# A change to a kernel

A Trainium2 kernel in raw Bass. Each change is traced through the code before it is run; then its result is given, and at the end why.

## The inputs

From the reference program:

~~~python
kernel_name = 'mk_macaron_d2_jaxref_r4_87f14c'
~~~

The reference program's inputs, by name, type and shape:

~~~text
L0_attn_x: float32 [4, 1024, 256]
L0_attn_W_qkv: float32 [768, 256]
L0_attn_W_o: float32 [256, 256]
L0_ffn_W_router: float32 [256, 4]
L0_ffn_W1: float32 [4, 256, 1024]
L0_ffn_b1: float32 [4, 1024]
L0_ffn_Wo: float32 [1024, 256]
L0_ffn_bo: float32 [256]
L0_ffn_ln_gamma: float32 [256]
L0_ffn_ln_beta: float32 [256]
L1_attn_Wqkv: float32 [256, 768]
L1_attn_bqkv: float32 [768]
L1_attn_gamma_q: float32 [256]
L1_attn_beta_q: float32 [256]
L1_attn_gamma_k: float32 [256]
L1_attn_beta_k: float32 [256]
L1_attn_Wo: float32 [256, 256]
L1_attn_bo: float32 [256]
L1_ffn_w_gate: float32 [704, 256]
L1_ffn_w_up: float32 [704, 256]
L1_ffn_w_down: float32 [256, 704]
~~~

## The kernel

This version passes the check below. Parts that the changes do not touch are left out, as marked.

~~~python
import math
from contextlib import ExitStack
from dataclasses import dataclass
import concourse.bass as bass
from concourse import mybir
F32 = mybir.dt.float32
BF16 = mybir.dt.bfloat16
I32 = mybir.dt.int32
U32 = mybir.dt.uint32
ALU = mybir.AluOpType
ACT = mybir.ActivationFunctionType
AX = mybir.AxisListType
P = 128
BATCH, SEQ, D = 4, 1024, 256
TOKENS = BATCH * SEQ
TILES = TOKENS // P
# ... lines 17 to 25 left out
FI = 704
KF = -(-FI // P)
# ... lines 28 to 90 left out
def reuse(eng, sem, t, per=1, back=2):
    if not isinstance(t, int) or t >= back:
        eng.wait_ge(sem, (t - back + 1) * per)
# ... lines 94 to 113 left out
        self.whole, self.at = whole, 0
# ... lines 115 to 140 left out
def setup_phase(nc, st, sem):
    made = sem("setup_made")
    with nc.Block() as block:
        @block.sync
        def _(sp):
            x = st.x_in.rearrange("(t p) d -> p t d", p=P)
            sp.dma_start(st.X[:, 0:4, :], x[:, 0:4, :]).then_inc(st.x_loaded[0], 16)
            sp.dma_start(st.w_router[:], st.router_in.rearrange("(k p) e -> p k e", p=P)).then_inc(st.router_loaded, 16)
        @block.gpsimd
        def _(pool):
            pool.memset(st.ident[:], 0.0).then_inc(made, 1)
# ... lines 152 to 188 left out
def route(nc, st, sem, tag, ctx, plan, psT, psY, psA, psL, psFirst, psT2, area=None, room=None, ahead=0):
# ... lines 190 to 216 left out
    group_sum, before = sb("group_sum", [P, EXPERTS]), two("before", [P, EXPERTS])
# ... lines 218 to 234 left out
    def sync(sp):
# ... lines 236 to 239 left out
        for q in range(1, 8):
            sp.dma_start(st.X[:, q * 4:q * 4 + 4, :], x[:, q * 4:q * 4 + 4, :]).then_inc(st.x_loaded[q], 16)
            if q == 2:
# ... lines 243 to 245 left out
                for row, src in ((st.bo_moe, st.bo_in), (st.gamma, st.gamma_in), (st.beta, st.beta_in)):
                    sp.dma_start(row[:], src.partition_broadcast(P)).then_inc(st.rows_loaded, 16)
# ... lines 248 to 252 left out
    def vector(dve):
# ... lines 254 to 257 left out
        def join(t, p):
# ... lines 259 to 261 left out
            dve.tensor_tensor(st.X[:, t, :], projected_in(t)[:, 0:D], st.X[:, t, :], ALU.add).then_inc(joined, 1)
        def measure(t, p):
# ... lines 264 to 281 left out
        def norm(t, p):
            i = t // G % 2
            dve.wait_ge(rooted, t // G + 1)
            for j in range(G):
                normalize(dve, XN[:, t + j, :], st.X[:, t + j, :], moments[i][:, j, :], rstd[i][:, j:j + 1]).then_inc(normed, 1)
# ... lines 287 to 323 left out
    def scalar(act):
        def evacuate(t, p):
            act.wait_ge(turned, t + 1)
            reuse(act, logit, t)
            act.activation(xnT[p % 2].rearrange("p k q -> p (k q)"), turned_in(t)[:, 0:D],
                           ACT.Copy).then_inc(evacuated, 1)
        def evacuate_y(t, p):
# ... lines 331 to 334 left out
            act.activation(yT[p % 2].rearrange("p k q -> p (k q)"), psY[:, 0:D], ACT.Copy).then_inc(yevac, 1)
# ... lines 336 to 351 left out
    def tensor(pe):
# ... lines 353 to 374 left out
        def router(t, p):
            pe.wait_ge(evacuated, t + 1)
# ... lines 377 to 385 left out
        def count_up(t, p):
# ... lines 387 to 391 left out
            mm = pe.matmul(ranks_in, st.upper_bf[:], oh.rearrange("p j e -> p (j e)"), start=True, stop=False,
                           skip_group_check=True)
# ... lines 394 to 398 left out
            if g > 0:
                mm = pe.matmul(ranks_in.rearrange("p (j e) -> p j e", e=EXPERTS), st.ones[:],
                               before[g % 2][:].unsqueeze(1).broadcast_to([P, G, EXPERTS]), start=False, stop=True,
                               skip_group_check=True)
# ... lines 403 to 456 left out
    def last_order_tensor(pe):
        def count(t, p):
            pe.wait_ge(choice, CHOICE * NG)
            if after_attention:
                pe.wait_ge(joined, TILES - ahead)
# ... lines 462 to 474 left out
        def list_slots(t, p):
            pe.wait_ge(table2, MARKED2)
            for column, column1, at in ((st.expert_col, st.expert_col, 0), (row2, row1, P)):
                pe.matmul(psA[0:1, at:at + SLOTS], column[:], is_slot2[:], start=True, stop=False, skip_group_check=True)
                pe.matmul(psA[0:1, at:at + SLOTS], column1[0:FQ, :], is_slot1[0:FQ, :], start=False, stop=True,
                          skip_group_check=True)
# ... lines 481 to 539 left out
    def weights_vector(dve):
        def take_b1(t, p):
            dve.wait_ge(b1_turned, 1)
            dve.tensor_copy(st.b1T[:], psY[:, 0:EXPERTS * KI]).then_inc(halved, 1)
# ... lines 544 to 569 left out
def experts(nc, st, sem, tag, ctx, r, psT, psH, psY, fp4=None, ring=TILES, w1=None, room=None, room_xr=None):
    names = "turned evacuated up set_bias gelu down out rooted normed scaled rowed arrived joined".split()
    (turned, evacuated, up, set_bias, gelu, down, out, rooted, normed, scaled, rowed, arrived, joined) = (sem(tag + n) for n in names)
# ... lines 573 to 599 left out
    def row(sp, t):
# ... lines 601 to 605 left out
    def sync(sp):
        def load(t, p):
# ... lines 608 to 616 left out
            sp.dma_start(xs[p][:], st.sorted_x[bass.ds(row(sp, t), P), :]).then_inc(x_in[p], 16)
# ... lines 618 to 621 left out
        def load_residual(t, p):
            reuse(sp, out, t, OUT)
            sp.dma_start(xr[p][:], st.sorted_x[bass.ds(row(sp, t), P), :]).then_inc(r_in[p], 16)
# ... lines 625 to 628 left out
    def tensor(pe):
# ... lines 630 to 641 left out
        def up_proj(t, p, half):
            if half == 0:
                pe.wait_ge(evacuated, t + 1)
# ... lines 645 to 653 left out
        def down_proj(t, p, half):
# ... lines 655 to 663 left out
            if half == UP - 1:
                mm.then_inc(down, 1)
        return [(0, turn), (1, lambda t, p: up_proj(t, p, 0)), (1.25, lambda t, p: up_proj(t, p, 1)),
                (2.5, lambda t, p: down_proj(t, p, 0)), (2.75, lambda t, p: down_proj(t, p, 1))]
    def scalar(act):
        def evacuate(t, p):
            act.wait_ge(turned, t + 1)
            reuse(act, up, t, UP)
            act.activation(xsT[p][:].rearrange("p k q -> p (k q)"), psT[:, 0:D],
                           ACT.Copy).then_inc(evacuated, 1)
# ... lines 674 to 684 left out
        return [(0, evacuate), (1.5, activate)]
    def vector(dve):
# ... lines 687 to 695 left out
        def finish(t, p):
            c = chain.at(t)
            dve.wait_ge(r_in[p], 8 * (t - p) + 16)
            dve.wait_ge(down, t + 1)
            reuse(dve, scaled, t, SCALE)
            reuse(dve, rooted, t)
            c.link(dve.tensor_tensor(y[p][:], psY[:, 0:D], xr[p][:], ALU.add))
# ... lines 703 to 705 left out
        def norm(t, p):
# ... lines 707 to 714 left out
        each = lambda a: a.unsqueeze(1).broadcast_to([P, TILES, EXPERTS])
        begun, number = st.begun[:, 0], st.begun[:, 1]
        region = each(st.region_f[:, 0, :])
        def find_latest(t, p):
# ... lines 719 to 723 left out
            for e in range(EXPERTS):
                c.done(dve.tensor_tensor_scan(st.latest[:, e, 1:], st.ones[:, 0:TILES], number[:, :, e], 0.0, ALU.mult, ALU.max))
# ... lines 726 to 739 left out
        def add_slots(t, p):
# ... lines 741 to 745 left out
            c.link(dve.tensor_tensor(gap, st.latest[:, :, 0:TILES].rearrange("p e t -> p t e"), begun, ALU.subtract))
            c.done(dve.scalar_tensor_tensor(out=old, in0=gap, scalar=float(P), in1=old, op0=ALU.mult, op1=ALU.add))
        def pick_new(t, p):
# ... lines 749 to 754 left out
            c.link(dve.tensor_tensor(gap, st.place[:].unsqueeze(2).broadcast_to([P, TILES, EXPERTS]), gap, ALU.is_gt))
            c.link(dve.tensor_tensor(new, new, gap, ALU.mult))
            c.done(dve.tensor_tensor(old, old, new, ALU.add))
        def place_results(t, p):
# ... lines 759 to 763 left out
            c.link(dve.tensor_reduce(rows[:], old, AX.X, ALU.add))
# ... lines 765 to 768 left out
        return ([(3, finish), (0, take_bias)] + [(0, quantize_weights)] * (fp4 is not None) +
                [(r.done_at + 1 + i, part, SLOTS) for i, part in enumerate(places)] +
                [(3.75, norm)] + [(3.75, set_spare_rows, SLOTS)] * (fp4 is None))
    def gpsimd(pool):
# ... lines 773 to 777 left out
        def scale(t, p):
# ... lines 779 to 782 left out
            if not isinstance(t, int) or t >= 2:
# ... lines 784 to 811 left out
    ends.evacuated, ends.gelu, ends.finished = (evacuated, SLOTS), (gelu, UP * SLOTS), (out, OUT * SLOTS)
# ... lines 813 to 829 left out
def score_queries(pe, st, out, sq, sk, piece):
    qt, c, n, h0, heads = piece
    diagonal = c * 512 + n == (qt + 1) * P and not hidden_by_vector(piece)
    for i in range(heads):
        mm = pe.matmul(out[:, i * n:(i + 1) * n], sq[0:SROWS, h0 + i, qt * P:(qt + 1) * P],
                       sk[0:SROWS, h0 + i, c * 512:c * 512 + n], start=i == 0, stop=not diagonal, skip_group_check=True)
    if diagonal:
        at = out[:, 0:heads * n].rearrange("p (h k) -> p h k", h=heads)[:, :, n - P:n]
        mm = pe.matmul(at, st.ident_bf[:], st.hide_k_after_q[:].unsqueeze(1).broadcast_to([P, heads, P]),
                       start=False, stop=True, skip_group_check=True)
    return mm
def row_maxima(dve, st, scores, piece):
# ... lines 842 to 845 left out
    return dve.tensor_reduce(st.part_max[:, c, h0:h0 + heads, qt],
                             scores[:, 0:heads * n].rearrange("p (h k) -> p h k", h=heads), AX.X, ALU.max)
# ... lines 848 to 858 left out
def queries_keys_values(nc, st, sem, tag, ctx, room_x, room, psT, psQ, psV, psS, arrived, joined, measured_at, free_q, free_s):
    names = "moment rooted normed turned evacuated qk high rest cut v v_out scored reduced hiding".split()
    moment, rooted, normed, turned, evacuated, qk, high, rest, cut, v_ready, v_out, scored, reduced, hiding = (sem(tag + n) for n in names)
    G = 4
    NG = TILES // G
# ... lines 864 to 877 left out
    def normalize_vector(dve):
        chain = Chain(dve, moment, MOMENTS, st.pause[:])
        def measure(t, p):
# ... lines 881 to 885 left out
            tiles = st.X[:, t:t + G, :]
# ... lines 887 to 890 left out
            for j in range(G):
                ins = dve.bn_stats(stats[i][:, j, :], st.X[:, t + j, :])
# ... lines 893 to 899 left out
        def norm(t, p):
            g, i = t // G, t // G % 2
            dve.wait_ge(rooted, g + 1)
            for j in range(G):
                normalize(dve, st.V[:, t + j, :], st.X[:, t + j, :], moments[i][:, j, :],
                          rstd[i][:, j:j + 1]).then_inc(normed, 1)
        return [(measured_at, measure, G), (lambda t: measured_at(t) + 1, norm, G)]
# ... lines 907 to 916 left out
    def vector(dve):
        def take_rest(g, p, c):
# ... lines 919 to 924 left out
            dve.tensor_tensor(remainder[c % 2][:], psQ[n % QBANKS], hi[c][:], ALU.subtract).then_inc(rest, 1)
            dve.wait_ge(rest, 2 * n + 1)
            dve.tensor_copy(mid[c][:], remainder[c % 2][:]).then_inc(rest, 1)
        return chunks(1.2, take_rest)
    def gpsimd(pool):
        def parts(g, p, c):
            n = g * CH + c
            pool.wait_ge(rest, 2 * (n + 1))
# ... lines 933 to 936 left out
    def sync(sp):
        def store(g, p, c):
            sp.wait_ge(cut, g * CH + c + 1)
            side, half = c // KD, c % KD
            for part, src in enumerate((hi, mid, low)):
# ... lines 942 to 956 left out
    def tensor(pe):
        def turn(g, p, j):
            n = g * G + j
            pe.wait_ge(normed, n + 1)
            if n >= 1:
                pe.wait_ge(evacuated, n)
            for k in range(KD):
                mm = pe.transpose(psT[:, k * P:(k + 1) * P], st.V[:, n, k * P:(k + 1) * P], st.ident[:])
            mm.then_inc(turned, 1)
        def project(g, p, c):
            n = g * CH + c
            if c == 0:
                pe.wait_ge(evacuated, (g + 1) * G)
# ... lines 970 to 973 left out
            if n >= QBANKS:
                pe.wait_ge(rest, 2 * (n - QBANKS) + 1)
# ... lines 976 to 986 left out
    def scalar(act):
        def evacuate(g, p, j):
# ... lines 989 to 991 left out
            act.activation(xnT[p][:, :, j * P:(j + 1) * P], psT[:, 0:D].rearrange("p (k q) -> p k q", k=KD),
                           ACT.Copy).then_inc(evacuated, 1)
# ... lines 994 to 1001 left out
        return chunks(0, evacuate) + chunks(1, take)
# ... lines 1003 to 1028 left out
    ends.e_free = [(rest, 2 * (NG * CH - QBANKS + i) + 1) for i in range(QBANKS)]
# ... lines 1030 to 1033 left out
def first_layer_phase(nc, st, sem):
    SCORES_AT, SCORES_PACE = 4.8, 0.11
    with ExitStack() as ctx:
# ... lines 1037 to 1043 left out
        st.gathered = st.va[:].rearrange("p i t h w -> p (i t h w)").rearrange("p (r d) -> p r d", d=D)
        st.maxed = sem("maxed")
# ... lines 1046 to 1050 left out
        q, scores, normalize_vector, normalize_gpsimd, q_ends = queries_keys_values(
            nc, st, sem, "q_", ctx, in_sq, in_pt[1], RT, [RY[:], RA[:], H0[:]], RL, [T, H1, Y], ends.arrived, ends.joined, ends.measured_at,
            ends.gelu, (ends.evacuated, ends.gelu, ends.finished))
        a = attention(nc, st, sem, "a_", ctx, out, q_ends)
        of = lambda part, engine, start, eng: (start, 1, part.n, part.unroll, part.loop, part.engines[engine](eng))
        tiles = lambda stages: (0, 1, TILES, 4, False, stages)
# ... lines 1057 to 1083 left out
def attention(nc, st, sem, tag, ctx, psO, ahead):
    names = "s_filled s_drained e_filled e_drained weighted o_out inverted v_set cleared spared".split()
    (s_filled, s_drained, e_filled, e_drained, weighted, o_out, inverted, v_set, cleared, spared) = (sem(tag + n) for n in names)
# ... lines 1087 to 1100 left out
    S, E = len(s_pieces), len(e_pieces)
    assert S == E
    last_diagonal = [max(j for j, piece in enumerate(e_pieces) if piece[:2] == (kt, kt // HALF)) for kt in range(BT)]
    last_e = [max(j for j, piece in enumerate(e_pieces) if piece[0] == kt) for kt in range(BT)]
# ... lines 1105 to 1140 left out
    def whole():
        for it in range(-1, ITS + 1):
            yield from order(it)
    s_place = {w: n for n, w in enumerate(w for w in whole() if w[0] in ("s", "max", "turn", "turn_y", "project"))}
    o_place = {w: n for n, w in enumerate(w for w in whole() if w[0] == "out")}
# ... lines 1146 to 1174 left out
    def gpsimd(pool):
# ... lines 1176 to 1192 left out
        for it in range(ITS):
            for kt in range(BT):
# ... lines 1195 to 1198 left out
                pool.affine_select(out=hidden, in_=hidden, compare_op=ALU.is_ge, fill=0.0, base=0,
                                   pattern=[[0, HG], [1, P]], channel_multiplier=-1).then_inc(cleared, 1)
    def tensor(pe):
# ... lines 1202 to 1212 left out
        def score_e(it, j):
# ... lines 1214 to 1225 left out
            for i in range(heads):
                mm = pe.matmul(out[:, i * n:(i + 1) * n],
                               sk[it % 3][0:KROW, h0 + i, kt * P:(kt + 1) * P],
                               sq[it % 3][0:KROW, h0 + i, q0:q0 + n],
                               start=i == 0, stop=True, skip_group_check=True)
            mm.then_inc(e_filled, 1)
        def weigh(it, kt):
            pe.wait_ge(e_drained, it * E + last_e[kt] + 1)
            pe.wait_ge(cleared, it * BT + kt + 1)
# ... lines 1235 to 1238 left out
            for c in range(kt // HALF, 2):
                q0 = max(kt * P, c * 512)
                for h in range(HG):
                    mm = pe.matmul(psO[32 * h:32 * h + 32, q0:(c + 1) * 512], va[it % 2][:, kt, h, :],
                                   PT[kt % 2][:, h, q0:(c + 1) * 512], start=kt == 0,
                                   stop=kt == HALF * (c + 1) - 1, skip_group_check=True)
# ... lines 1245 to 1250 left out
        def turn_out(it, c):
            out = free_s(s_place["turn", it, c])
            pe.wait_ge(o_out, o_place["out", it, c] + 1)
            for i in range(HALF):
                mm = pe.transpose(out[:, i * P:(i + 1) * P], ou[:, (c * HALF + i) * P:(c * HALF + i + 1) * P],
                                  st.ident[:])
            mm.then_inc(s_filled, 1)
        def turn_y(it, t):
# ... lines 1259 to 1261 left out
            for k in range(KD):
                mm = pe.transpose(out[:, k * P:(k + 1) * P], st.V[:, t, k * P:(k + 1) * P], st.ident[:])
# ... lines 1264 to 1270 left out
        for kind, it, which in whole():
# ... lines 1272 to 1285 left out
    def vector(dve):
# ... lines 1287 to 1315 left out
        def join(it, t):
            place = s_place["project", it, t]
            dve.wait_ge(s_filled, place + 1)
            dve.tensor_tensor(st.X[:, t, :], psS[place % RING][:, 0:D], st.X[:, t, :], ALU.add).then_inc(s_drained, 1)
        for kind, it, which in whole():
# ... lines 1321 to 1332 left out
    def scalar(act):
# ... lines 1334 to 1355 left out
        for kind, it, which in whole():
# ... lines 1357 to 1363 left out
def quantize(dve, c, x, v, m, scale, inverse):
    blocks = x.shape[1]
    wide = lambda a: a.unsqueeze(2).broadcast_to([P, blocks, BLOCK])
    c.link(dve.tensor_reduce(scale, x, AX.X, ALU.max, apply_absolute_value=True))
# ... lines 1368 to 1374 left out
def divide_by_scale(dve, c, x, v, scale, inverse):
    blocks = x.shape[1]
    c.link(dve.tensor_reduce(scale, x, AX.X, ALU.max, apply_absolute_value=True))
# ... lines 1378 to 1383 left out
class Fp4Weights:
    STEPS = 9
    def __init__(self, nc, st, ctx):
        self.st, self.loaded = st, st.fp4_loaded
        sb = lambda n, s, d=F32: ctx.enter_context(nc.sbuf_tensor("fw_" + n, s, d))
        self.raw = [sb("gate", [P, KF, D]), sb("up", [P, KF, D]), sb("down", [P, KD, KF * P])]
        self.whole, self.rest = FI // P, FI % P
        self.pieces = [(i, r, None) for i in (0, 1) for r in range(KF)]
        self.pieces += [(2, r, c) for r in range(KD) for c in range(KF // KD)]
    def load(self, sp):
        st, raw, whole = self.st, self.raw, self.whole
# ... lines 1395 to 1401 stand in the diff
        self.v, self.m = sb("v", [P, D]), sb("m", [P, D])
        self.scale, self.inverse = sb("scale", [P, D // BLOCK]), sb("inverse", [P, D // BLOCK])
    def source(self, n):
        i, r, c = self.pieces[n]
        return self.raw[i][:, r, :] if i < 2 else self.raw[2][:, r, c * D:(c + 1) * D]
# ... lines 1407 to 1416 stand in the diff
        c = Chain(dve, self.quant, self.STEPS).at(n)
        dve.wait_ge(self.quant, self.STEPS * n)
        blocked = lambda a: a.rearrange("p (b e) -> p b e", e=BLOCK)
        x, vv, mm = blocked(self.source(n)), blocked(self.v[:]), blocked(self.m[:])
        back = quantize(dve, c, x, vv, mm, self.scale[:], self.inverse[:])
        c.link(dve.tensor_tensor(vv, vv, mm, ALU.subtract))
        c.done(dve.tensor_tensor(x, vv, back, ALU.mult))
        c.end()
    def turn(self, pe, n, ps):
        pe.wait_ge(self.quant, self.STEPS * (n + 1))
        src = self.source(n)
        for k in range(KD):
            mm = pe.transpose(ps[:, D + k * P:D + (k + 1) * P], src[:, k * P:(k + 1) * P], self.st.ident[:])
        mm.then_inc(self.turned, 1)
    def put(self, act, n, ps):
        i, r, c = self.pieces[n]
        act.wait_ge(self.turned, n + 1)
        for k in range(KD):
            if i < 2:
                width = min(P, FI - r * P)
                dst = (self.st.w_gate, self.st.w_up)[i][:, k, r * P:r * P + width]
            else:
                width, dst = P, self.st.w_down[:, c * KD + k, r * P:(r + 1) * P]
            act.activation(dst, ps[:, D + k * P:D + k * P + width], ACT.Copy).then_inc(self.out, 1)
class FeedForwardBuffers:
    def __init__(self, nc, st, ctx):
        sb = lambda n, s, d=F32: ctx.enter_context(nc.sbuf_tensor("ff_" + n, s, d))
        XB, HB = D // BLOCK, FI // BLOCK
# ... lines 1445 to 1455 left out
        self.sil = [sb(f"sil{i}", [P, FI]) for i in (0, 1)]
        gate_rows, up_rows, down_rows = st.fp4.raw
        self.hv = [down_rows[:, i, 0:FI] for i in (0, 1)]
        self.hm = [sb(f"hm{i}", [P, FI], BF16) for i in (0, 1)]
        self.hscale = [sb(f"hscale{i}", [P, HB, 2])[:, :, 0] for i in (0, 1)]
        self.hinv = sb("hinv", [P, HB])
        self.hq = [gate_rows[:].rearrange("p r d -> p (r d)")[:, i * KF * P:(i + 1) * KF * P] for i in (0, 1)]
        self.hqT = [up_rows[:].rearrange("p r (a q) -> p (r a) q", q=P)[:, i * KF:(i + 1) * KF, :] for i in (0, 1)]
def feed_forward(st, sem, tag, work, psT, psGate, psUp, psH, psY, ready, free, joined=None, result=None):
    names = ("moment rooted shifted normed normq xdone turned evacuated gated upped silu multiplied hquant hdone "
             "hturned hevac down added padded xmag hmag").split()
    (moment, rooted, shifted, normed, normq, xdone, turned, evacuated, gated, upped, silu, multiplied, hquant, hdone,
     hturned, hevac, down, added, padded, xmag, hmag) = (sem(tag + n) for n in names)
    MOMENTS, NORMQ, XD, HQ, HD2 = 3, 3, 1, 6, 2
    DIVIDED = 4
    XB, HB = D // BLOCK, FI // BLOCK
    written = sem(tag + "written")
    OUT_TILES = 4
# ... lines 1474 to 1479 stand in the diff
            sp.wait_ge(added, t + OUT_TILES)
            sp.dma_start(rows[:, t:t + OUT_TILES, :], st.X[:, t:t + OUT_TILES, :]).then_inc(written, 16)
        sp.wait_ge(written, 16 * (TILES // OUT_TILES))
    def vector(dve):
        moment_chain = Chain(dve, moment, MOMENTS, st.pause[:], tiles=2)
        x_chain = Chain(dve, normq, NORMQ, tiles=2)
        h_chain = Chain(dve, hquant, HQ)
        def pad(t, p):
            if "pad" in free:
                dve.wait_ge(*free["pad"])
            for i in (0, 1):
                dve.memset(hq[i][:, FI:], 0.0).then_inc(padded, 1)
        def measure(t, p):
            c, i = moment_chain.at(t), p // 2
            reuse(dve, normed, t, back=4)
            if isinstance(t, int) and t == 0:
                pad(t, p)
            dve.wait_ge(ready, t + 2)
            if joined:
                pair = st.X[:, bass.ds(t, 2), :]
                dve.tensor_tensor(pair, pair, st.gathered[:, bass.ds(t, 2), :], ALU.add).then_inc(joined, 2)
                dve.wait_ge(joined, t + 2)
            take_moments_of_pair(dve, c, st.X, t, stats[i], moments[i], LN_EPS)
            c.end()
        def divide_x(t, p):
            c, i = x_chain.at(t), p // 2
            dve.wait_ge(normed, t + 2)
            reuse(dve, xdone, t, XD, back=4)
            divide_by_scale(dve, c, blocked(xn[i][:]), blocked(xv[i][:]), xscale[i], xinv[:])
        def round_x(t, p):
# ... lines 1510 to 1514 left out
        def multiply(t, p):
            dve.wait_ge(upped, t + 1)
            dve.wait_ge(silu, t + 1)
            dve.tensor_tensor(psUp[:, 0:FI], psUp[:, 0:FI], sil[p % 2][:], ALU.mult).then_inc(multiplied, 1)
        def divide_h(t, p):
            c, i = h_chain.at(t), p % 2
            dve.wait_ge(multiplied, t + 1)
            reuse(dve, hdone, t, HD2)
            divide_by_scale(dve, c, blocked(psUp[:, 0:FI]), blocked(hv[i]), hscale[i], hinv[:])
        def round_h(t, p):
            c, i = h_chain.at(t), p % 2
            c.n = DIVIDED
            dve.wait_ge(hmag, t + 1)
# ... lines 1528 to 1537 stand in the diff
        def root(t, p):
            i = p // 2
            pool.wait_ge(moment, MOMENTS * (t + 2))
            reuse(pool, normed, t, back=4)
            pool.tensor_tensor(rstd[i][:], moments[i][:, :, 1], st.minus_half[:].broadcast_to([P, 2]),
                               ALU.pow).then_inc(rooted, 2)
            pool.wait_ge(rooted, t + 2)
            pool.tensor_tensor(shift[i][:], moments[i][:, :, 0], rstd[i][:], ALU.mult).then_inc(shifted, 1)
            pool.wait_ge(shifted, t + 1)
            pool.tensor_tensor(shift[i][:], st.zeros[:, 0:2], shift[i][:], ALU.subtract).then_inc(shifted, 1)
        def finish_x(t, p):
            c, i = x_chain.at(t), p // 2
            pool.wait_ge(normq, NORMQ * (t + 2))
            reuse(pool, turned, t, back=4)
# ... lines 1552 to 1555 left out
        def finish_h(t, p):
# ... lines 1557 to 1560 left out
            c.done(pool.tensor_tensor(blocked(hq[i][:, 0:FI]), blocked(hv[i]),
# ... lines 1562 to 1564 left out
    def scalar(act):
        def norm(t, p):
            i = p // 2
            act.wait_ge(shifted, t + 2)
            reuse(act, normq, t, NORMQ, back=4)
            for j in (0, 1):
                act.activation(xn[i][:, j * D:(j + 1) * D], st.X[:, t + j if j else t, :], ACT.Identity,
                               bias=shift[i][:, j:j + 1], scale=rstd[i][:, j:j + 1]).then_inc(normed, 1)
        def size_x(t, p):
            act.wait_ge(normq, NORMQ * t + DIVIDED)
            act.activation(xm[p // 2][:], xv[p // 2][:], ACT.Abs, scale=2.0 ** 22).then_inc(xmag, 2)
        def size_h(t, p):
            act.wait_ge(hquant, HQ * t + DIVIDED)
            act.activation(hm[p % 2][:], hv[p % 2], ACT.Abs, scale=2.0 ** 22).then_inc(hmag, 1)
        def evacuate(t, p):
            act.wait_ge(turned, t + 1)
            reuse(act, upped, t)
            act.activation(xqT[p % 2][:].rearrange("p k q -> p (k q)"), psT[:, 0:D], ACT.Copy).then_inc(evacuated, 1)
        def gate(t, p):
            act.wait_ge(gated, t + 1)
            reuse(act, multiplied, t)
            act.activation(sil[p % 2][:], psGate[:, 0:FI], ACT.Silu).then_inc(silu, 1)
        def evacuate_h(t, p):
# ... lines 1588 to 1594 stand in the diff
                pe.wait_ge(*free[stage])
        def turn(t, p):
# ... lines 1597 to 1602 stand in the diff
        def project(t, p, w, out):
            for a, b in ((0, 512), (512, FI)):
                for k in range(KD):
                    mm = pe.matmul(out[:, a:b], xqT[p % 2][:, k, :], w[:, k, a:b], start=k == 0, stop=k == KD - 1)
            return mm
        def gate_proj(t, p):
            pe.wait_ge(evacuated, t + 1)
            reuse(pe, silu, t, back=1)
            first(t, "gate")
            project(t, p, st.w_gate, psGate).then_inc(gated, 1)
        def up_proj(t, p):
            if not isinstance(t, int) or t >= 1:
                pe.wait_ge(hquant, HQ * (t - 1) + DIVIDED)
            first(t, "up")
            project(t, p, st.w_up, psUp).then_inc(upped, 1)
        def turn_h(t, p):
            pe.wait_ge(hdone, HD2 * (t + 1))
            reuse(pe, hevac, t, back=1)
            first(t, "turn_h")
# ... lines 1622 to 1636 stand in the diff
        (hquant, HQ * (TILES - 1) + DIVIDED), (hevac, TILES), (added, TILES))
    return Part(TILES, 4, True, tensor=tensor, scalar=scalar, vector=vector, gpsimd=gpsimd), write_result, ends
LINEAR_LOADS = 17
def load_linear(sp, st):
    for row, src in ((st.lin_bias[:], st.lin_b_in), (st.lin_gamma[:], st.lin_gk_in),
                     (st.lin_beta[:], st.lin_bk_in), (st.lin_bo[:], st.lin_bo_in)):
        sp.dma_start(row, src.partition_broadcast(P)).then_inc(st.lin_loaded, 16)
    for column, a, src in ((st.lin_gamma_col, 0, st.lin_gq_in), (st.lin_gamma_col, 1, st.lin_gk_in),
# ... lines 1645 to 1655 left out
def linear_attention(nc, st, sem, tag, ctx, w1, gT, psA, psT, psQ, psO, psS, ready, free, joined):
    names = ("moment rooted normed turned evacuated qk_made v_made biased rooted2 scaled affine squared_k kturned "
             "kevac pairs copied cleared weighed updated stated o_out o_turned divided yturned yevac out added "
             "shifted set_v set_s halves").split()
    (moment, rooted, normed, turned, evacuated, qk_made, v_made, biased, rooted2, scaled, affine, squared_k, kturned,
     kevac, pairs, copied, cleared, weighed, updated, stated, o_out, o_turned, divided, yturned, yevac, out, added,
# ... lines 1662 to 1688 left out
    row = sb("row", [P, 1], I32)
# ... lines 1690 to 1698 left out
    def gpsimd(pool):
        def prepare(t, p):
# ... lines 1701 to 1704 left out
            pool.iota(row[:], pattern=[[0, 1]], base=0, channel_multiplier=1).then_inc(halves, 1)
# ... lines 1706 to 1713 left out
        def root(t, p):
            pool.wait_ge(moment, MOMENTS * (t + 2))
            reuse(pool, normed, t, back=4)
            pool.tensor_tensor(rstd[p // 2][:], moments[p // 2][:, :, 1], st.minus_half[:].broadcast_to([P, 2]),
                               ALU.pow).then_inc(rooted, 2)
        def shift(t, p):
            pool.wait_ge(normed, t - p % 2 + 2)
            pool.tensor_tensor(st.X[:, t, :], st.X[:, t, :], st.lin_bo[:], ALU.add).then_inc(shifted, 1)
# ... lines 1722 to 1733 left out
        def select(t, p):
            for rg in range(ROWG):
                pool.wait_ge(copied, ROWG * t + rg + 1)
                a = at[p % 2][:, rg, :].rearrange("p (a q) -> p a q", a=4)
                pool.affine_select(out=a, in_=a, compare_op=ALU.is_ge, fill=0.0, base=0,
                                   pattern=[[0, 4], [1, P]], channel_multiplier=-1).then_inc(cleared, 1)
        return [(0, prepare), (7, select), (6, affine_k), (3, shift), (1, root, 2), (5, root_qk)]
    def vector(dve):
# ... lines 1742 to 1744 left out
        def prepare(t, p):
# ... lines 1746 to 1751 left out
            h.link(dve.tensor_scalar(odd[:], row[:], 4, 1, ALU.logical_shift_right, ALU.bitwise_and))
# ... lines 1753 to 1757 left out
        def measure(t, p):
            c, i = moment_chain.at(t), p // 2
            dve.wait_ge(ready, t + 2)
            reuse(dve, rooted, t, back=4)
            take_moments_of_pair(dve, c, st.X, t, stats[i], moments[i], LN_EPS)
            c.end()
        def norm(t, p):
            i = p // 2
            dve.wait_ge(rooted, t + 2)
            reuse(dve, turned, t, back=3)
            for j in (0, 1):
                normalize(dve, xn[i][:, j, :], st.X[:, t + j if j else t, :], moments[i][:, j, :],
# ... lines 1770 to 1781 left out
        def bias_qkv(t, p):
# ... lines 1783 to 1790 left out
            reuse(dve, updated, t, back=4)
# ... lines 1792 to 1827 left out
        def add(t, p):
            dve.wait_ge(out, t + 1)
            dve.wait_ge(shifted, t + 1)
            dve.tensor_tensor(st.X[:, t, :], psZ[:, 0:D], st.X[:, t, :], ALU.add).then_inc(added, 1)
        return [(8, take_state), (6, scale_qk), (0, measure, 2), (2, norm, 2), (1, prepare), (5, bias_qkv), (8, divide), (9, add)]
    def scalar(act):
        def evacuate(t, p):
            act.wait_ge(turned, t + 1)
            reuse(act, v_made, t)
            act.activation(xnT[p % 2].rearrange("p k q -> p (k q)"), psX[:, 0:D], ACT.Copy).then_inc(evacuated, 1)
        def square(t, p):
# ... lines 1839 to 1842 left out
            for c in range(KD):
                for e in (0, 1):
                    act.activation(halfq[p % 2][:, c, e, :], psT[:, c * P:(c + 1) * P], ACT.Square,
                                   bias=beta_half[:, c, e:e + 1], scale=gamma_half[:, c, e:e + 1]).then_inc(kevac, 1)
            for c in range(KD):
                act.activation(kerT[p % 2][:, c, :], psT[:, D + c * P:D + (c + 1) * P], ACT.Square,
# ... lines 1849 to 1864 left out
        def evacuate_y(t, p):
            act.wait_ge(yturned, t + 1)
            reuse(act, out, t)
            act.activation(yT[p % 2].rearrange("p k q -> p (k q)"), psT[:, 0:D], ACT.Copy).then_inc(yevac, 1)
        return [(8, evacuate_o), (7, lambda t, p: copy_pairs(t, p, (0, 1))), (9, evacuate_y),
                (7, lambda t, p: copy_pairs(t, p, (2, 3))), (4, evacuate), (6, square), (6, square_k)]
    def tensor(pe):
# ... lines 1872 to 1874 left out
        def pair(t, p):
            first(t, "pair")
            pe.wait_ge(kevac, KEVAC * (t + 1))
            pe.wait_ge(evacuated, min(t + 3, TILES))
            pe.wait_ge(biased, BIAS * min(t + 1, TILES - 1) + V_BIASED)
            if t >= 2:
                pe.wait_ge(divided, DIVIDED * (t - 1))
            if t >= 3:
                pe.wait_ge(added, t - 2)
            for c in range(KD):
                for rg in range(ROWG):
                    rows = slice(32 * rg, 32 * rg + 32)
                    mm = pe.matmul(psA[rg][:, c * 2 * P:(c + 1) * 2 * P], kerT[p % 2][rows, c, :],
                                   halfq[p % 2][rows, c, :, :].rearrange("p e q -> p (e q)"), start=c == 0, stop=True,
                                   skip_group_check=True)
            mm.then_inc(pairs, 1)
        def project_qk(t, p):
# ... lines 1892 to 1894 left out
            pe.wait_ge(evacuated, t + 1)
# ... lines 1896 to 1900 left out
        def turn(t, p):
            first(t, "turn")
            pe.wait_ge(normed, t + 1)
            if t >= 1:
                pe.wait_ge(evacuated, t)
            if t >= 3:
                pe.wait_ge(copied, ROWG * (t - 3) + 1)
            for k in range(KD):
                mm = pe.transpose(psX[:, k * P:(k + 1) * P], xn[p // 2][:, p % 2, k * P:(k + 1) * P], st.ident[:])
# ... lines 1910 to 1919 left out
        def out_proj(t, p):
            pe.wait_ge(yevac, t + 1)
            if t >= 1:
                pe.wait_ge(added, t)
            if t + 2 < TILES:
                pe.wait_ge(copied, ROWG * (t + 2) + 4)
            else:
                pe.wait_ge(copied, ROWG * TILES)
# ... lines 1928 to 1930 left out
        def turn_o(t, p):
            pe.wait_ge(o_out, t + 1)
            pe.wait_ge(copied, ROWG * min(t + 1, TILES - 1) + 3)
            if t >= 1:
                pe.wait_ge(divided, DIVIDED * t)
            for a in range(4):
                mm = pe.transpose(psR[:, a * P:(a + 1) * P], oT[p % 2][:, a * P:(a + 1) * P], st.ident[:])
            mm.then_inc(o_turned, 1)
        def turn_qk(t, p):
# ... lines 1940 to 1944 left out
            for a in (0, 1):
                for k in range(KD):
                    mm = pe.transpose(psT[:, (a * KD + k) * P:(a * KD + k + 1) * P],
                                      qn[p % 2][:, a, k * P:(k + 1) * P], st.ident[:])
            mm.then_inc(kturned, 1)
        def weigh(t, p):
# ... lines 1951 to 1954 left out
            if not begins:
                pe.wait_ge(stated, STATED * states_before(t))
                for c in range(KD):
                    for rg in range(ROWG):
                        rows = slice(32 * rg, 32 * rg + 32)
                        pe.matmul(psO[rows, c * 2 * P:(c + 1) * 2 * P], state[t % 2][rows, c, :],
                                  halfq[p % 2][rows, c, :, :].rearrange("p e q -> p (e q)"), start=c == 0,
                                  stop=False, skip_group_check=True)
            pe.wait_ge(cleared, ROWG * (t + 1))
            for c in range(KD):
                for e in (0, 1):
                    for rg in range(ROWG):
                        a = 2 * c + e
                        mm = pe.matmul(psO[32 * rg:32 * rg + 32, a * P:(a + 1) * P], vv[p][:, head(c, rg, e), :],
                                       at[p % 2][:, rg, a * P:(a + 1) * P], start=begins and a == 0,
                                       stop=True, skip_group_check=True)
            mm.then_inc(weighed, 1)
        def update(t, p):
            first(t, "update")
# ... lines 1974 to 1976 left out
            for c in range(KD):
                for rg in range(ROWG):
                    h0 = head(c, rg, 0)
                    mm = pe.matmul(psS[32 * rg:32 * rg + 32, c * SW:(c + 1) * SW],
                                   ker[p % 2][:, c * P + 32 * rg:c * P + 32 * rg + 32],
                                   vv[p][:, h0:h0 + 2, 0:HD + 1], start=t % BT == 0 and c == 0, stop=True,
                                   skip_group_check=True)
            mm.then_inc(updated, 1)
        def turn_y(t, p):
            pe.wait_ge(divided, DIVIDED * (t + 1))
            pe.wait_ge(kevac, KEVAC * min(t + 3, TILES))
            if t >= 1:
                pe.wait_ge(yevac, t)
            for k in range(KD):
                mm = pe.transpose(psT[:, k * P:(k + 1) * P], y[p % 2][:, k * P:(k + 1) * P], st.ident[:])
            mm.then_inc(yturned, 1)
        return [(7, pair), (9, turn_y), (5, project_qk), (4, turn), (5, project_v), (6, turn_qk), (8, turn_o), (9, out_proj),
                (7, weigh), (7, update)]
    ends = Store()
    ends.stated, ends.copied, ends.yevac, ends.added, ends.o_out = ((stated, STATED * states_before(TILES)),
        (copied, ROWG * TILES), (yevac, TILES), (added, TILES), (o_out, TILES))
    return Part(TILES, 4, False, tensor=tensor, scalar=scalar, vector=vector, gpsimd=gpsimd), ends
def second_layer_phase(nc, st, sem, result):
    FF, LIN, LAST = SLOTS - 4.75, SLOTS + 29.75, SLOTS + 63
    st.lin_loaded = sem("lin_loaded")
    with ExitStack() as ctx:
        ps = lambda n, w: ctx.enter_context(nc.psum_tensor("s_" + n, [P, w], F32))
        T, HH, R0, R1, Y = ps("T", 512), ps("HH", 1024), ps("R0", 1024), ps("R1", 1024), ps("Y", 512)
        half = lambda bank, i: bank[:, i * 512:(i + 1) * 512]
        work = FeedForwardBuffers(nc, st, ctx)
        r = route(nc, st, sem, "r1_", ctx, Plan(first_tiles=16, delay=16, steps=3, hop=2), half(R0, 0), half(R0, 1), half(R1, 0),
                  half(R1, 1), Y, T, work.sil, ahead=PROJECTED)
        e, gather, ends = experts(nc, st, sem, "e1_", ctx, r, T, [half(HH, 0), half(HH, 1)], Y, fp4=st.fp4)
# ... lines 2010 to 2016 stand in the diff
        g, write_result, _ = feed_forward(st, sem, "f1_", work, T, R0, HH, R1, Y, lends.added[0], free, result=result)
        of = lambda part, engine, start, eng: (start, 1, part.n, part.unroll, part.loop, part.engines[engine](eng))
        rest = lambda engine, eng: (of(f, engine, FF, eng), of(l, engine, LIN, eng), of(g, engine, LAST, eng))
        block = ctx.enter_context(nc.Block(no_gpsimd_drain=True))
        @block.sync
        def _(sp):
            r.sync(sp)
            interleave(sp, of(e, "sync", 0, sp))
# ... lines 2025 to 2027 left out
        def _(pe):
            interleave(pe, of(e, "tensor", 0, pe), *r.tensor(pe), *rest("tensor", pe))
        @block.scalar
        def _(act):
            ends.load_gelu(act)
            interleave(act, of(e, "scalar", 0, act), *r.scalar(act), *rest("scalar", act))
        @block.vector
        def _(dve):
            interleave(dve, of(e, "vector", 0, dve), *r.vector(dve), *rest("vector", dve))
        @block.gpsimd
        def _(pool):
            interleave(pool, of(e, "gpsimd", 0, pool), *r.gpsimd(pool), (0, 1, TILES, 4, False, gather(pool)),
                       *rest("gpsimd", pool))
def build(nc, ins, out):
    st = Store()
    st.x_in = ins["x_in"]
    st.router_in = ins["router_in"]
    st.w1_in = ins["w1_in"]
    st.b1_in = ins["b1_in"]
    st.wo_moe_in = ins["wo_moe_in"]
    st.bo_in = ins["bo_in"]
    st.gamma_in = ins["gamma_in"]
    st.beta_in = ins["beta_in"]
    st.qkv_in = ins["qkv_in"]
    st.wo_attn_in = ins["wo_attn_in"]
    st.w_gate_in = ins["w_gate_in"]
    st.w_up_in = ins["w_up_in"]
    st.w_down_in = ins["w_down_in"]
    st.lin_qkv_in = ins["lin_qkv_in"]
    st.lin_b_in = ins["lin_b_in"]
    st.lin_gq_in = ins["lin_gq_in"]
    st.lin_bq_in = ins["lin_bq_in"]
    st.lin_gk_in = ins["lin_gk_in"]
    st.lin_bk_in = ins["lin_bk_in"]
    st.lin_wo_in = ins["lin_wo_in"]
    st.lin_bo_in = ins["lin_bo_in"]
# ... lines 2064 to 2073 left out
    st.sorted_x = nc.dram_tensor("sorted_x", [EXPERTS * REGION, D], F32, kind="Internal").ap()
    st.sorted_y = nc.dram_tensor("sorted_y", [SLOTS * P, D], F32, kind="Internal").ap()
    st.qk_parts = nc.dram_tensor("qk_parts", [3, 2, ITS, HG * HD, SEQ], BF16, kind="Internal").ap()
    with ExitStack() as ctx:
        def sb(name, shape, dt=F32):
            return ctx.enter_context(nc.sbuf_tensor(name, shape, dt))
        st.X = sb("X", [P, TILES, D])
        st.ident = sb("ident", [P, P])
        st.ident_bf = sb("ident_bf", [P, P], BF16)
        st.ones = sb("ones", [P, P])
        st.ones_bf = sb("ones_bf", [P, P], BF16)
        st.upper_bf = sb("upper_bf", [P, P], BF16)
        st.hide_k_after_q = sb("hide_k_after_q", [P, P], BF16)
        st.zeros = sb("zeros", [P, D])
        st.minus_half = sb("minus_half", [P, 1])
        st.half = sb("half", [P, 1])
        st.pause = sb("pause", [P, 1])
        st.w_router = sb("w_router", [P, KD, EXPERTS])
        st.slot = sb("slot", [P, TILES], U32)
        st.result_row = sb("result_row", [P, TILES], U32)
        st.place, st.count = sb("place", [P, TILES]), sb("count", [P, EXPERTS])
        st.onehot = sb("onehot", [P, TILES, EXPERTS], BF16)
        st.begun = sb("begun", [P, 2, TILES, EXPERTS])
        st.latest = sb("latest", [P, EXPERTS, 1 + TILES])
        st.apart_i, st.number_i = sb("apart", [P, P], I32), sb("number", [P, 1], I32)
        st.any_bf, st.upto_bf, st.ahead_bf = (sb(n, [P, P], BF16) for n in ("any", "upto", "ahead"))
        st.expert_col, st.region_col = sb("expert_col", [P, 1]), sb("region_col", [P, 1])
        st.expert_of = sb("expert_of", [P, 2, SLOTS], I32)
        st.row_of = sb("row_of", [P, 2, SLOTS], I32)
        whole = lambda name, *shape: (sb(name + "_i", [P, *shape], I32), sb(name + "_f", [P, *shape]))
        st.slot_i, st.slot_f = whole("slot_number", SLOTS)
        st.late_i, st.late_f = whole("late", 4, EXPERTS)
        st.region_i, st.region_f = whole("region", 4, EXPERTS)
        st.router_loaded = nc.alloc_semaphore("router_loaded")
        st.weights_loaded = nc.alloc_semaphore("weights_loaded")
        st.b1_loaded, st.zeros_stored, st.rows_loaded, st.wo_loaded = (
            nc.alloc_semaphore(n) for n in ("b1_loaded", "zeros_stored", "rows_loaded", "wo_loaded"))
        st.fp4_loaded = nc.alloc_semaphore("fp4_loaded")
        st.x_loaded = [nc.alloc_semaphore(f"x_loaded{q}") for q in range(8)]
        st.bo_moe = sb("bo_moe", [P, D])
        st.gamma = sb("gamma", [P, D])
        st.beta = sb("beta", [P, D])
        st.w_qkv = sb("w_qkv", [P, KD, 3 * D])
        st.wo_attn = sb("wo_attn", [P, KD, D])
        st.wo_moe = sb("wo_moe", [P, KI, D])
        st.b1_rows = sb("b1_rows", [EXPERTS * KI, P])
        st.b1T = sb("b1T", [P, EXPERTS * KI])
        run(setup_phase)
        st.stacked = [nc.alloc_semaphore(f"stacked{i}") for i in range(3)]
        st.V = sb("V", [P, TILES, D])
# ... lines 2124 to 2135 left out
        st.w_gate = sb("w_gate", [P, KD, FI])
        st.w_up = sb("w_up", [P, KD, FI])
        st.w_down = sb("w_down", [P, KF, D])
        st.fp4 = Fp4Weights(nc, st, ctx)
        st.lin_w = sb("lin_w", [P, KD, 3 * D])
        st.lin_wo = sb("lin_wo", [P, KD, D])
        st.lin_bias = sb("lin_bias", [P, 3 * D])
        st.lin_gamma = sb("lin_gamma", [P, D])
        st.lin_beta = sb("lin_beta", [P, D])
        st.lin_gamma_col = sb("lin_gamma_col", [P, 2, KD])
        st.lin_beta_col = sb("lin_beta_col", [P, 2, KD])
        st.lin_bo = sb("lin_bo", [P, D])
        st.gathered = st.V
        run(second_layer_phase, out)
def kernel(**inputs):
# ... lines 2151 to 2157 left out
    arrays = {
# ... lines 2159 to 2170 left out
        "w_down_in": a["L1_ffn_w_down"],
# ... lines 2172 to 2188 left out
~~~

## The check

Each version is built for the chip and then run in the instruction-level simulator with its race detector on. The run must end, and the outputs must be finite and agree with the reference within bounds. A version can fail by a data race, a semaphore race, a deadlock, NaN or inf, wrong values, a read of memory that it has not written, or a refusal by the build. The simulator fills memory that was never written with NaN and refuses most reads of bytes that still belong to an earlier tile. The race detector takes semaphore waits and drains, with what follows from them, as order. Queue order serves between TensorE's matmuls and transposes, except in the row-tile case below; on another engine it does not order a compute instruction's write after an earlier compute instruction's read, whatever the distance. It also counts as data races, when nothing orders them, two engines on one PSUM bank and 32-partition quadrant, reads included; two matmuls from different row tiles of one tiling mode into one bank and quadrant; and two Pool instructions in which different Q7 cores both read or both write the same 16 partitions, the cores being counted from each operand's start partition. A wait on an engine's compute instruction covers its earlier compute instructions. Most reads of SBUF or PSUM bytes last written under another tensor's name are refused, padding included.

## Change 1, to the kernel above

~~~diff
--- before.py
+++ after.py
@@ -1395,7 +1395,9 @@
         for w, src in ((raw[0], st.w_gate_in), (raw[1], st.w_up_in)):
             sp.dma_start(w[:, 0:whole, :], src[0:whole * P, :].rearrange("(r p) d -> p r d", p=P)).then_inc(self.loaded, 16)
             sp.dma_start(w[0:self.rest, whole, :], src[whole * P:FI, :]).then_inc(self.loaded, 16)
-        sp.dma_start(raw[2][:, :, 0:FI], st.w_down_in.rearrange("(r p) f -> p r f", p=P)).then_inc(self.loaded, 16)
+        down = st.w_down_in.rearrange("(r p) f -> p r f", p=P)
+        sp.dma_start(raw[2][:, :, 0:FI], down).then_inc(self.loaded, 16)
+        sp.dma_start(raw[2][:, :, FI:], down[:, :, whole * P:FI]).then_inc(self.loaded, 16)
     def allocate(self, nc, sem, ctx):
         sb = lambda n, s, d=F32: ctx.enter_context(nc.sbuf_tensor("fw_" + n, s, d))
         self.quant, self.turned, self.out, self.cleared = (sem("fw_" + n) for n in ("quant", "turned", "out", "cleared"))
@@ -1407,10 +1409,9 @@
     def clear(self, dve):
         raw, rest, whole = self.raw, self.rest, self.whole
         dve.memset(raw[0][rest:P, whole, :], 0.0)
-        dve.memset(raw[1][rest:P, whole, :], 0.0)
-        dve.memset(raw[2][:, :, FI:], 0.0).then_inc(self.cleared, 1)
+        dve.memset(raw[1][rest:P, whole, :], 0.0).then_inc(self.cleared, 1)
         dve.wait_ge(self.cleared, 1)
-        dve.wait_ge(self.loaded, 16 * 5)
+        dve.wait_ge(self.loaded, 16 * 6)
     def quantize(self, dve, n):
         if n == 0:
             self.clear(dve)
@@ -1474,6 +1475,10 @@
     stats, moments, rstd, shift, xn, xv, xm, xscale = (work.stats, work.moments, work.rstd, work.shift, work.xn, work.xv, work.xm, work.xscale)
     xinv, xq, xqT, sil, hv, hm, hscale, hinv, hq, hqT = (work.xinv, work.xq, work.xqT, work.sil, work.hv, work.hm, work.hscale, work.hinv, work.hq, work.hqT)
     blocked = lambda a: a.rearrange("p (b e) -> p b e", e=BLOCK)
+    outs = psY[:, 0:D], psT[:, D:2 * D]
+    WHOLE, REST = FI // P, FI % P
+    BEHIND = 4
+    last = [slice(i * REST, (i + 1) * REST) for i in (0, 1)]
     def write_result(sp):
         rows = result.rearrange("(t p) d -> p t d", p=P)
         for t in range(0, TILES, OUT_TILES):
@@ -1528,10 +1533,11 @@
             add_magnitude(dve, c, hv[i], hm[i][:])
             c.end()
         def add(t, p):
-            dve.wait_ge(down, t + 1)
-            dve.scalar_tensor_tensor(out=st.X[:, t, :], in0=psY[:, 0:D], scalar=0.5, in1=st.X[:, t, :],
-                                     op0=ALU.mult, op1=ALU.add).then_inc(added, 1)
-        return [(8, multiply), (8, divide_h), (0, measure, 2), (3, divide_x, 2), (4, round_x, 2), (8, round_h), (10, add)]
+            for j, out in enumerate(outs):
+                dve.wait_ge(down, t + j + 1)
+                row = st.X[:, t + j if j else t, :]
+                dve.scalar_tensor_tensor(out=row, in0=out, scalar=0.5, in1=row, op0=ALU.mult, op1=ALU.add).then_inc(added, 1)
+        return [(8, multiply), (8, divide_h), (0, measure, 2), (3, divide_x, 2), (4, round_x, 2), (8, round_h), (11, add, 2)]
     def gpsimd(pool):
         x_chain = Chain(pool, xdone, XD, tiles=2)
         h_chain = Chain(pool, hdone, HD2)
@@ -1588,7 +1594,7 @@
             act.wait_ge(hturned, t + 1)
             reuse(act, down, t)
             act.activation(hqT[p % 2].rearrange("p k q -> p (k q)"), psH[:, 0:KF * P], ACT.Copy).then_inc(hevac, 1)
-        return [(8, size_h), (6, evacuate), (3, size_x, 2), (7, gate), (9, evacuate_h), (2, norm, 2)]
+        return [(6, evacuate), (8, size_h), (3, size_x, 2), (7, gate), (9, evacuate_h), (2, norm, 2)]
     def tensor(pe):
         def first(t, stage):
             if isinstance(t, int) and t == 0 and stage in free:
@@ -1597,6 +1603,8 @@
             first(t, "turn")
             pe.wait_ge(xdone, XD * (t - p % 2 + 2))
             reuse(pe, evacuated, t, back=1)
+            if p % 2 == 0 and (not isinstance(t, int) or t >= BEHIND + 2):
+                pe.wait_ge(added, t - BEHIND)
             for k in range(KD):
                 mm = pe.transpose(psT[:, k * P:(k + 1) * P], xq[p // 2][:, p % 2, k * P:(k + 1) * P], st.ident[:])
             mm.then_inc(turned, 1)
@@ -1622,15 +1630,21 @@
             if isinstance(t, int) and t == 0:
                 pe.wait_ge(padded, 2)
             for k in range(KF):
-                mm = pe.transpose(psH[:, k * P:(k + 1) * P], hq[p % 2][:, k * P:(k + 1) * P], st.ident[:])
+                a = k * P if k < WHOLE else WHOLE * P - p % 2 * REST
+                mm = pe.transpose(psH[:, k * P:(k + 1) * P], hq[p % 2][:, a:a + P], st.ident[:])
             mm.then_inc(hturned, 1)
         def down_proj(t, p):
             pe.wait_ge(hevac, t + 1)
-            reuse(pe, added, t, back=1)
+            reuse(pe, added, t)
             first(t, "down")
-            for k in range(KF):
-                mm = pe.matmul(psY[:, 0:D], hqT[p % 2][:, k, :], st.w_down[:, k, :], start=k == 0, stop=k == KF - 1)
-            mm.then_inc(down, 1)
+            if p % 2:
+                pe.wait_ge(evacuated, min(t + BEHIND + 1, TILES) if isinstance(t, int) else t + BEHIND + 1)
+            for k in range(WHOLE):
+                pe.matmul(outs[p % 2], hqT[p % 2][:, k, :], st.w_down[:, k, :], start=k == 0, stop=False, skip_group_check=True)
+            if p % 2:
+                for i, out in enumerate(outs):
+                    pe.matmul(out, hqT[i][last[i], WHOLE, :], st.w_down[last[i], WHOLE, :], start=False, stop=True,
+                              skip_group_check=True).then_inc(down, 1)
         return [(6, turn), (7, gate_proj), (10, down_proj), (9, turn_h), (7, up_proj)]
     ends = Store()
     ends.evacuated, ends.silu, ends.divided, ends.hevac, ends.added = ((evacuated, TILES), (silu, TILES),
@@ -2010,7 +2024,7 @@
         free = {"turn": ends.evacuated, "up": ends.gelu, "down": ends.finished, "pad": (st.fp4.turned, len(st.fp4.pieces))}
         f, _, fends = feed_forward(st, sem, "f0_", work, T, R0, HH, R1, Y, ends.arrived, free, joined=ends.joined)
         free = {"turn": fends.silu, "project_qk": fends.divided, "pair": fends.hevac, "weigh": fends.added,
-                "update": fends.evacuated}
+                "update": fends.added}
         l, lends = linear_attention(nc, st, sem, "l_", ctx, ends.w1, ends.gT, [half(R0, 0), half(R0, 1), half(R1, 0), half(R1, 1)],
                                     half(HH, 1), half(HH, 0), Y[:], T[:], fends.added[0], free, (ends.joined, TILES))
         free = {"turn": lends.stated, "gate": lends.copied, "up": lends.yevac, "turn_h": lends.added, "down": lends.o_out}
~~~

### Trace

1. Hunks, in order.
 - `load`: a sixth DMA writes `raw[2][:, :, FI:]` (columns 704:768) from `w_down_in` columns 640:704, on `loaded`.
 - `clear`: the memset of that area goes, `cleared` moves to the `raw[1]` memset, and the wait becomes 96.
 - `feed_forward`: `outs = psY[:, 0:256], psT[:, 256:512]`, WHOLE=5, REST=64, BEHIND=4, `last` = 0:64 and 64:128.
 - `add`: works on a pair, stage 11, step 2.
 - `scalar`: `evacuate` moves before `size_h`.
 - `turn`: even tiles wait on `added`.
 - `turn_h`: chunk 5 starts at 640 or 576.
 - `down_proj`: five full chunks per tile; both remainders at the odd tile as K=64 matmuls; new waits.
 - `free["update"]` becomes `fends.added`.

2. Load and clear. `raw[2]` is [128, 2, 768]. DMAs write 0:704 and 704:768, which are disjoint, and every byte is written. Six DMAs give 96, and the wait is for the full total, so no partial count can satisfy it. Clearing touches `raw[0]` and `raw[1]` partitions 64:128 of chunk 5, which the DMAs (0:64) do not write. The wait on the second memset covers the first. Closed.

3. Are the duplicated weights correct? `quantize` works on 256-column pieces in blocks; piece c=2 holds 512:768. The zero padding used to start at 704 on a block boundary (FI // BLOCK blocks), and 640 is 704 less 64. A BLOCK that divides 64 gives identical quantized copies. BLOCK's line is left out; `hv` is blocked over 704 and D=256 is blocked too, so BLOCK divides gcd(704, 256)=64. `put` then gives `w_down[0:64, 5]` and `w_down[64:128, 5]` both features 640:704.

4. `turn_h`. Even tile: a=640, columns 640:768, so partitions 0:64 of chunk 5 hold features 640:704 and 64:128 hold the padding written by `pad`. Odd tile: a=576, columns 576:704, so partitions 64:128 hold 640:704. `last[0]`=0:64 on `hqT[0]` and `last[1]`=64:128 on `hqT[1]` both meet the proper weights. Operand starts 0 and 64 agree between lhsT and rhs, K=64, N=256 within one bank. Values are right.

5. Accumulation bits. Even tile 0: `psY` gets start at k=0, then four adds, and stays open. Tile 1: `psT[:, 256:512]` gets start, four adds, then remainder 0 into `psY` and remainder 1 into `psT`. Can a start in between clear the bits? In `psY` nothing else of this part writes. In bank T, the transposes of `turn` do clear bits, but the whole T group sits inside one odd `down_proj` call with no turn inside it. By the Trainium skill's PSUM page the clear reaches only the bank and quadrants written, so starting T leaves Y open and intact. Closed.

6. Row tiles. Remainder 0 is rows 0:64 into bank Y, remainder 1 rows 64:128 into bank T. They never share a bank. The K=128 matmuls before them are another tiling mode, so they are not two row tiles of one mode. Can the two `down` increments swap? The Trainium skill's TensorE page states that matmuls complete in program order even across row groups, so value t+1 (t even) comes from the `psY` matmul. Closed.

7. Bank T between PE and ACT. PE step s issues turn(s-6), gate(s-7), down(s-10), turn_h(s-9), up(s-7). At down(1), step 11, turns 0..5 are issued; the wait is `evacuated` >= 6. Middle: down(15), step 25, turns to 19, wait 20. Last: down(31), wait min(36, 32)=32. In the loop t+5 counts turn(t+4), issued earlier in the same step. So no evacuation of T[:, 0:256] overlaps the T matmuls.

8. Bank T between PE or ACT and DVE. After down(1) the next turn is 6: even, >= 6, waits `added` >= 2, both adds done. Turn(20) follows down(15), waits 16. Odd turn(21) follows down(16), which touches only `psY`. Evacuate(20) follows turn(20), hence the adds. Evacuate(21) precedes down(17) by its wait for 22, and add(17) follows `down`. So ACT and DVE never read T together. In the tail, down(29) and down(31) have no turn between; `reuse(pe, added, t)` gives `added` >= 28 and >= 30, the previous pair complete.

9. Bank Y. down(2) waits `added` >= 1, which is add(0), the only reader of `psY`. down(3) waits 2. While DVE does add(0) after `down`=1, PE does not write Y. Closed.

10. `hqT` reuse. `evacuate_h(t)` waits `down` >= t-1. t=2: `down` >= 1, the first remainder of down(1), the last reader of `hqT[0]`. t=3: `down` >= 2, the last reader of `hqT[1]`. t=30: 29; t=31: 30. All right, though for even t this now depends on the odd call.

11. Does that dependence make a cycle? For even t, evacuate_h(t) is at ACT step t+9 and down(t-1) at PE step t+9. down(t-1) needs `hevac` >= t (ACT step t+8) and `evacuated` >= t+4, evacuate(t+3), now first in ACT step t+9; that one needs turn(t+3), earlier in the PE step, and `upped` >= t+2, up(t+1) of PE step t+8. turn_h(t) comes after down(t-1) in the same PE step, so evacuate_h can follow. No cycle.

12. Other edge: even turn(u) at PE step u+6 needs add pair u-6 at DVE step u+5. That DVE step first needs multiply(u-3) with up(u-3) of PE step u+4, and round_h(u-3) with size_h(u-3) in ACT step u+5 behind evacuate(u-1), whose turn is in PE step u+5. down(u-5) is in PE step u+5 also. All earlier. The body of `interleave` is left out; stages running in list order is what the printed orders imply.

13. Moving `evacuate` ahead of `size_h`: does anything lose cover? `evacuate` writes `xqT` under its own `upped` wait, and norm, size_x and gate keep their predecessors. The later `add` removes no wait for others: `xq` reuse is covered by multiply's `upped`, placed earlier in the DVE order.

14. `add`: row t waits t+1, row t+1 waits t+2; each has one PSUM and one SBUF input, legal on VectorE. The last pair, 30, runs at step 41. `write_result` and linear's `ready` read counts that still rise one per tile in order.

15. Neighbouring parts. Linear has `psO`=Y and `psS`=T. `weigh` and `update` both wait for `added`=32; both sit at 34.5+7=41.5 on FF's scale, after step 41, so no cycle. For the last feed-forward, `turn` waits `stated` and `down` waits `o_out` before Y and T are used. Before the first one, T is freed by `ends.evacuated` ahead of turn(0), which precedes every down on PE.

16. Weighing: the riskiest new access is the `psT[:, 256:512]` output sharing a bank with the transposes. It is closed by `pe.wait_ge(added, t - BEHIND)` on one side and the `evacuated` wait with BEHIND + 1 on the other. The residue is the left-out `interleave` and the detector's view of the two row-tile increments. No fault was found; the forecast is a pass.

Verdict before the run: it passes the check (chance of passing: 84 in 100).

### Result

The version passed the check.

## Why change 1 passed

A near version failed with a data race:

~~~text
PsumBankConflict: PSUM bank conflict (core 0): Activation READ(s_T) and the earlier PE WRITE(s_T) both use PSUM bank 0, partitions 0-31, and nothing orders them: the earlier instruction is PE instruction #5167 and engine Activation is only synchronized with PE instructions through #5158.
Prior Instruction I-19308 :  PE Matmult out=[dt.float32@s_T_set+256:[[512, 128], [1, 256]]] in=[dt.float32@w_down_set+1024:[[1536, 128], [1, 256]], dt.float32@fw_up_set+1280:[[1536, 128], [1, 128]]] start_tensor_calc=False stop_tensor_calc=False tile_size=(128, 128) tile_position=(0, 0) 
[cut]
~~~

From that version to this one:

~~~diff
--- before.py
+++ after.py
@@ -1478,4 +1478,5 @@
     outs = psY[:, 0:D], psT[:, D:2 * D]
     WHOLE, REST = FI // P, FI % P
+    BEHIND = 4
     last = [slice(i * REST, (i + 1) * REST) for i in (0, 1)]
     def write_result(sp):
@@ -1594,5 +1595,5 @@
             reuse(act, down, t)
             act.activation(hqT[p % 2].rearrange("p k q -> p (k q)"), psH[:, 0:KF * P], ACT.Copy).then_inc(hevac, 1)
-        return [(8, size_h), (6, evacuate), (3, size_x, 2), (7, gate), (9, evacuate_h), (2, norm, 2)]
+        return [(6, evacuate), (8, size_h), (3, size_x, 2), (7, gate), (9, evacuate_h), (2, norm, 2)]
     def tensor(pe):
         def first(t, stage):
@@ -1603,4 +1604,6 @@
             pe.wait_ge(xdone, XD * (t - p % 2 + 2))
             reuse(pe, evacuated, t, back=1)
+            if p % 2 == 0 and (not isinstance(t, int) or t >= BEHIND + 2):
+                pe.wait_ge(added, t - BEHIND)
             for k in range(KD):
                 mm = pe.transpose(psT[:, k * P:(k + 1) * P], xq[p // 2][:, p % 2, k * P:(k + 1) * P], st.ident[:])
@@ -1635,4 +1638,6 @@
             reuse(pe, added, t)
             first(t, "down")
+            if p % 2:
+                pe.wait_ge(evacuated, min(t + BEHIND + 1, TILES) if isinstance(t, int) else t + BEHIND + 1)
             for k in range(WHOLE):
                 pe.matmul(outs[p % 2], hqT[p % 2][:, k, :], st.w_down[:, k, :], start=k == 0, stop=False, skip_group_check=True)
~~~

The change puts the odd tile's down projection in `psT[:, D:2 * D]`, the same bank that `turn` writes and ACT's `evacuate` reads at `psT[:, 0:D]`. Disjoint columns do not help. The check counts two engines on one bank and quadrant, and the Trainium skill's PSUM page gives the same rule for trn2.

The near version's message names a PE write to `s_T_set+256`. Its inputs `w_down_set+1024` and `fw_up_set+1280` are chunk k=4 of an odd tile, since `hqT[1]` starts at 768 and 768 + 4·128 = 1280. The ACT reader is likely `evacuate`. It knows PE only through #5158, and the write is #5167. That gap fits the last transpose of `turn`, then four `gate_proj` matmuls (5159 to 5162), then k=0 to 4 (5163 to 5167). So `evacuate` of tile t+4 waited only for its own turn, while down(t) came later on PE.

This version adds `pe.wait_ge(evacuated, min(t + BEHIND + 1, TILES) ...)`: down(15) waits for 20, and turns up to 19 are issued by then. On the other side, `pe.wait_ge(added, t - BEHIND)` holds turn(20) until 16 adds are done, so a new turn and its evacuation meet neither the open group nor DVE's read of it.

The trace in hindsight. The forecast was right. Steps 7 and 8 decided it: they name bank T as the risk and close both sides with the two new waits, and the near version's message is the conflict that step 7 excludes. Their numbers recount: down(15) waits for 20, down(17) for 22, turn(20) for 16. Step 3 rested on the left-out line of `BLOCK`, steps 11 and 12 on the left-out body of `interleave`, and step 13 partly on the left-out lines of `finish_x`. The pass settles those doubts for the simulator, including the two row-tile increments on `down`. Whether the move of `evacuate` ahead of `size_h` is needed was not run.

To carry over. When a second matmul output moves into spare columns of a PSUM bank that another engine reads, check by bank and quadrant that every reader on another engine has finished before the matmuls or waits for them, that the next writer of the bank waits until the new output has been read, or that its reader waits for that writer, and that two readers on different engines are ordered against each other too.
